# A change to a kernel

A Trainium2 kernel in Tile for eight cores. Each change is traced through the code before it is run; then its result is given, and at the end why.

## The inputs

From the reference program:

~~~python
kernel_name = 'mk_adaln_d1_jaxref_r4_b07c2d'
_drawn_inputs = setup_float32
def setup_float32(seed: int=0):
    np.random.seed(seed)
    _w = jnp.asarray
    def _L0_attn_setup():
        import jax, jax.numpy as jnp
        import numpy as np
        B, P, D = (8, 256, 256)
        H, N = (16, 64)
        key = jax.random.key(0)
        k1, k2, k3 = jax.random.split(key, 3)
        inputs = jax.random.normal(k1, (B, P, D), dtype=jnp.float32)
        w_qkv = jax.random.normal(k2, (H, 3, D, N), dtype=jnp.float32) * 0.05
        w_o = jax.random.normal(k3, (N * H, D), dtype=jnp.float32) * 0.05
        return {'inputs': inputs, 'w_qkv': w_qkv, 'w_o': w_o}
    _L0_attn_in = _L0_attn_setup()
    def _L0_ffn_setup():
        import jax, jax.numpy as jnp
        import numpy as np
        B, S, HID, DFF, E, K = (4, 512, 256, 1024, 8, 512)
        key = jax.random.key(0)
        ks = jax.random.split(key, 4)
        sc_h = 1.0 / np.sqrt(HID)
        sc_f = 1.0 / np.sqrt(DFF)
        return {'x': jax.random.normal(ks[0], (B, S, HID), jnp.float32), 'router_w': jax.random.normal(ks[1], (HID, E), jnp.float32) * sc_h, 'router_b': jnp.zeros((E,), jnp.float32), 'w1': jax.random.normal(ks[2], (E, HID, DFF), jnp.float32) * sc_h, 'b1': jnp.zeros((E, DFF), jnp.float32), 'w2': jax.random.normal(ks[3], (E, DFF, HID), jnp.float32) * sc_f, 'b2': jnp.zeros((E, HID), jnp.float32)}
    _L0_ffn_in = _L0_ffn_setup()
    _L0_c = _w((lambda *s: np.random.randn(*s).astype(np.float32) * 0.05)(8, 256))
    _L0_wmod = _w((lambda *s: np.random.randn(*s).astype(np.float32) * 0.05)(256, 6 * 256) * 256 ** (-0.5))
    _d = {'L0_attn_inputs': _L0_attn_in['inputs'], 'L0_attn_w_qkv': _L0_attn_in['w_qkv'], 'L0_attn_w_o': _L0_attn_in['w_o'], 'L0_ffn_router_w': _L0_ffn_in['router_w'], 'L0_ffn_router_b': _L0_ffn_in['router_b'], 'L0_ffn_w1': _L0_ffn_in['w1'], 'L0_ffn_b1': _L0_ffn_in['b1'], 'L0_ffn_w2': _L0_ffn_in['w2'], 'L0_ffn_b2': _L0_ffn_in['b2'], 'L0_c': _L0_c, 'L0_wmod': _L0_wmod}
    _x0 = _d['L0_attn_inputs']
    _d['L0_attn_inputs'] = jax.random.normal(jax.random.fold_in(jax.random.key(0), 1), (8, 1024, 256), dtype=_x0.dtype)
    del _x0
    return _d
def setup_float32(seed=0):
    import zlib
    import numpy as np
    out = dict(_drawn_inputs(seed))
    spreads = {'L0_ffn_router_b': (0.0, 2.0), 'L0_ffn_b1': (0.0, 2.0), 'L0_ffn_b2': (0.0, 2.0)}
    factors = {'L0_attn_w_qkv': 3.036, 'L0_attn_w_o': 3.014}
    for name, (base, spread) in spreads.items():
        noise = np.random.default_rng([zlib.crc32(name.encode()), seed]).standard_normal(out[name].shape)
        drawn = base * np.exp(spread * noise) if base else spread * noise
        out[name] = jnp.asarray(drawn.astype(out[name].dtype))
    for name, factor in factors.items():
        out[name] = (out[name] * factor).astype(out[name].dtype)
    return out
def setup_inputs():
    return {k: jnp.asarray(v).astype(jnp.bfloat16) for k, v in setup_float32(0).items()}
~~~

## The kernel

This version passes the check below. Parts that the changes do not touch are left out, as marked.

~~~python
import numpy as np
import concourse.bass as bass
import concourse.tile as tile
from concourse import mybir
# ... lines 5 to 10 stand in the diff
GROUPS = [list(range(8))]
MESH = ("core_a", "core_b", "hbm")
D = 256
T = 1024
NT = T // 128
H = 16
N = 64
E = 8
# ... lines 19 to 29 left out
def kernel(tc, ins, outs):
# ... lines 31 to 39 left out
    b2_d = ins["L0_ffn_b2"]
# ... lines 41 to 44 left out
    with ExitStack() as st:
        cpool = st.enter_context(tc.tile_pool(name="const", bufs=1))
        wpool = st.enter_context(tc.tile_pool(name="w", bufs=1))
        work = st.enter_context(tc.tile_pool(name="work", bufs=2))
        ph1 = ExitStack()
        kvp = st.enter_context(tc.tile_pool(name="kv", bufs=1))
        apool = ph1.enter_context(tc.tile_pool(name="attn", bufs=1))
        ptp = ph1.enter_context(tc.tile_pool(name="pt", bufs=8))
        pap = ph1.enter_context(tc.tile_pool(name="pa", bufs=5))
        qtp = ph1.enter_context(tc.tile_pool(name="qt", bufs=4))
        awk = ph1.enter_context(tc.tile_pool(name="awk", bufs=2))
        ps_s = ph1.enter_context(tc.tile_pool(name="ps_s", bufs=3, space=bass.MemoryType.PSUM))
        ps_a = ph1.enter_context(tc.tile_pool(name="ps_a", bufs=1, space=bass.MemoryType.PSUM))
# ... lines 58 to 76 left out
        def load_wq(h0, h1):
            nc.sync.dma_start(out=wq_sb[:, h0:h1].rearrange("p h a n -> p (h a) n"), in_=wqv[:, 3 * h0:3 * h1, :])
# ... lines 79 to 88 left out
        nc.sync.dma_start(out=rb_sb[:], in_=rb_d.rearrange("(o e) -> o e", o=1).broadcast_to([128, E]))
        b1_sb = wpool.tile([128, E, 8], BF16, name="b1_sb")
        b1f = wpool.tile([128, E, 8], F32, name="b1f")
        b2_sb = wpool.tile([128, D], BF16, name="b2_sb")
        nc.sync.dma_start(out=b1_sb[:], in_=b1_d.rearrange("e (p q) -> p e q", q=8))
# ... lines 94 to 96 left out
        w2_sb = wpool.tile([128, E, 8, D], BF16, name="w2_sb")
        for e in range(E):
            nc.sync.dma_start(out=w2_sb[:, e], in_=w2_d[e].rearrange("(p q) d -> p q d", q=8))
        iota_i = cpool.tile([128, 128], I32, name="iota_i")
        iota_p = cpool.tile([128, 1], I32, name="iota_p")
        iota_pf = cpool.tile([128, 1], F32, name="iota_pf")
        iota_b = cpool.tile([128, 128], BF16, name="iota_b")
        ident = cpool.tile([128, 128], BF16, name="ident")
# ... lines 105 to 112 left out
        def silu_c1():
            nc.gpsimd.tensor_copy(c32[:], c_sb[:])
            nc.scalar.activation(sg[:], c32[:], AF.Exp, scale=-1.0)
            nc.gpsimd.tensor_scalar(out=sg[:], in0=sg[:], scalar1=1.0, scalar2=None, op0=ALU.add)
        def silu_c2():
            nc.vector.reciprocal(sg[:], sg[:])
            nc.gpsimd.tensor_tensor(out=sc[:], in0=sg[:], in1=c32[:], op=ALU.mult)
# ... lines 120 to 125 left out
        def mod_columns(b0):
            mps = ps_s.tile([128, 4, 3], F32, name="mps", tag="sps")
# ... lines 128 to 135 left out
        def mod_gate(b, g):
            gps = ps_s.tile([128, D], F32, name="gps", tag="sps")
# ... lines 138 to 144 left out
            nc.vector.tensor_scalar(out=sgn, in0=gps[:], scalar1=0.0, scalar2=2.0, op0=ALU.is_ge, op1=ALU.mult)
            nc.vector.scalar_tensor_tensor(out=g[:], in0=sgn, scalar=-1.0, in1=gps[:], op0=ALU.add, op1=ALU.mult)
# ... lines 147 to 149 left out
        gb = cpool.tile([128, D], F32, name="gb")
# ... lines 151 to 159 left out
        va = kvp.tile([128, NT, H * N], BF16, name="va")
# ... lines 161 to 192 left out
        def proj_half(pr, a, qh, dst, eng=None, ring=False):
# ... lines 194 to 203 left out
            else:
                nc.scalar.copy(dst, pp[:])
        def f_k(pr, qh):
            proj_half(pr, 1, qh, KT[:, pr, qh * 512:(qh + 1) * 512])
        def f_q(pr, qh, eng=None):
            q = qtp.tile([128, 512], BF16, name="qt")
            proj_half(pr, 0, qh, q[:], eng, eng is not None)
            QT[(pr, qh)] = q
        def f_v(g, tp, eng=None):
            vps = (ps_a.tile([128, 2, 4, 64], F32, name="vps", tag="fl") if g else
                   ps_s.tile([128, 2, 4, 64], F32, name="vps", tag="sps"))
# ... lines 215 to 221 left out
            dst = va[:, 2 * tp:2 * tp + 2, 256 * g:256 * g + 256]
            if eng is None:
                with tc.high_priority():
                    nc.vector.tensor_copy(dst, vps[:].rearrange("p t h n -> p t (h n)"))
            else:
                nc.scalar.copy(dst, vps[:].rearrange("p t h n -> p t (h n)"))
# ... lines 228 to 232 left out
        def row_sums(u, half):
            if half == 0:
                accs[u].append(ps_a.tile([128, 512], F32, name="lsum", tag="fl"))
# ... lines 236 to 240 left out
        def scores(cell):
# ... lines 242 to 244 left out
            for kt in (2 * c, 2 * c + 1):
                sps = ps_s.tile([128, 2, 512], F32, name="sps", tag="sps")
                for hd in range(2):
                    p0 = hd * 64
                    nc.tensor.matmul(sps[:, hd, :], lhsT=KT[p0:p0 + 64, pr, kt * 128:(kt + 1) * 128],
                                     rhs=q[p0:p0 + 64, :], start=True, stop=True)
                pt = ptp.tile([128, 2, 512], BF16, name="pt")
                nc.scalar.activation(pt[:], sps[:], AF.Exp, scale=0.125)
                pts[(u, kt)] = pt
        def pair_sum(cell):
            u, c = cell
            if u < 15 or c < 2:
                pa = pap.tile([128, 2, 512], BF16, name="pa")
                eng = nc.vector if c % 2 else nc.gpsimd
                eng.tensor_tensor(out=pa[:], in0=pts[(u, 2 * c)][:], in1=pts[(u, 2 * c + 1)][:], op=ALU.add)
                pas[(u, c)] = pa
        def av(cell):
# ... lines 262 to 271 left out
            if u == 15 and c >= 2:
                if c == 2:
                    accs[u].append(ps_a.tile([128, 512], F32, name="lsum", tag="fl"))
# ... lines 275 to 284 left out
            for kt in (k0, k1):
                for i in range(4):
                    nc.tensor.matmul(acc[32 * i:32 * i + 32, :],
                                     lhsT=va[:, kt, pr * 128 + 32 * i:pr * 128 + 32 * i + 32],
# ... lines 289 to 301 left out
        def finish_sums(u):
            lts[u] = awk.tile([128, 512], F32, name="lt", bufs=1)
            nc.vector.transpose(lts[u][:], accs[u][1][:])
        rls = {}
        def finish_rec(u):
            ltc = lts[u][:].rearrange("p (b c) -> p b c", c=32)
            for h2 in range(2):
                for r in range(2):
                    d = 64 * h2 + 32 * r
                    nc.vector.tensor_tensor(out=lall[d:d + 32, u, :], in0=ltc[64 * h2:64 * h2 + 32, :, 0],
                                            in1=ltc[64 * h2 + 32:64 * h2 + 64, :, 0], op=ALU.add)
            rls[u] = awk.tile([128, 16], F32, name="rl")
            nc.vector.reciprocal(rls[u][:], lall[:, u, :])
        def finish_unit(u):
            pr, qh = units[u]
            acc = accs.pop(u)[0]
            rl = rls.pop(u)
            last = u == 15
            if not last:
                o_sb = osb.pop(u)
            rb = awk.tile([128, 512], F32, name="rb")
            if last:
                for k in range(2):
                    nc.vector.transpose(rb[:, 256 * k:256 * k + 256].rearrange("p (b c) -> p b c", c=32),
                                        rl[:, 8 * k:8 * k + 8].unsqueeze(2).broadcast_to([128, 8, 32]))
                    nc.vector.tensor_tensor(out=cT[:, pr, qh * 512 + 256 * k:qh * 512 + 256 * k + 256],
                                            in0=acc[:, 256 * k:256 * k + 256], in1=rb[:, 256 * k:256 * k + 256],
                                            op=ALU.mult)
                return
            nc.vector.transpose(rb[:].rearrange("p (b c) -> p b c", c=32),
                                rl[:].unsqueeze(2).broadcast_to([128, 16, 32]))
            nc.gpsimd.tensor_tensor(out=cT[:, pr, qh * 512:(qh + 1) * 512], in0=o_sb[:], in1=rb[:], op=ALU.mult)
        n2 = cpool.tile([128, NT, D], BF16, name="n2")
        sco = cpool.tile([128, E, NT], F32, name="sco")
        rbf = cpool.tile([128, E], F32, name="rbf")
        mv2 = cpool.tile([128, NT, 2], F32, name="mv2")
        rs2 = cpool.tile([128, NT], F32, name="rs2")
        def f_wog(prs):
            for pr in prs:
# ... lines 341 to 352 stand in the diff
            nc.gpsimd.tensor_copy(spw[:], sp[:].unsqueeze(3).broadcast_to([128, 2, 3, 128]))
            nc.vector.tensor_scalar(out=triu[:], in0=iota_b[:], scalar1=iota_pf[:], scalar2=None, op0=ALU.is_gt)
            for k, (shift, nb) in enumerate(SHIFTS):
                nc.vector.tensor_scalar(out=jsall[:, k, :], in0=iota_i[:, 0:16], scalar1=shift, scalar2=None,
                                        op0=ALU.logical_shift_left)
        wp2 = cpool.tile([128, 2, 2, E], BF16, name="wp2")
        sw2 = cpool.tile([128, 2, 2, E], BF16, name="sw2")
# ... lines 360 to 364 left out
        def f_wp():
            t1 = work.tile([128, 2, E], F32, name="wpf")
            nc.vector.tensor_tensor(out=t1[:], in0=rw_sb[:], in1=modc[:, 4, :].unsqueeze(2).broadcast_to([128, 2, E]),
                                    op=ALU.mult)
            split(wp2, t1)
            t2 = work.tile([128, 2, E], F32, name="wpf2")
            nc.vector.tensor_tensor(out=t2[:], in0=rw_sb[:], in1=modc[:, 3, :].unsqueeze(2).broadcast_to([128, 2, E]),
                                    op=ALU.mult)
            split(sw2, t2)
        def f_cst():
            cps = ps_s.tile([128, 2, 2, E], F32, name="cstp", tag="sps")
            for k, src in enumerate((wp2, sw2)):
                for j in range(2):
                    nc.tensor.matmul(cps[:, k].rearrange("p a e -> p (a e)"), lhsT=ones[:],
                                     rhs=src[:, j].rearrange("p a e -> p (a e)"), start=(j == 0), stop=(j == 1))
            ct = work.tile([128, 2, 2, E], F32, name="cstt")
            nc.vector.tensor_copy(ct[:], cps[:])
            nc.vector.tensor_tensor(out=cst[:], in0=ct[:, :, 0], in1=ct[:, :, 1], op=ALU.add)
            nc.vector.tensor_tensor(out=cst[:, 1], in0=cst[:, 1], in1=rbf[:], op=ALU.add)
# ... lines 384 to 386 left out
        def f_xt(j):
            tp = ps_s.tile([128, T], BF16, name="xtp", tag="sps")
            for t in range(NT):
                nc.tensor.transpose(tp[:, t * 128:(t + 1) * 128], x_sb[:, t, j:D:2], ident[:])
            xT[j] = half_n2(j)
            nc.vector.tensor_copy(xT[j], tp[:])
        def f_xw():
            xp = ps_s.tile([128, NT, 2, E], F32, name="xwp", tag="sps")
# ... lines 395 to 399 left out
            nc.vector.tensor_tensor(out=xw[:], in0=xw[:], in1=xp[:, :, 1], op=ALU.add)
# ... lines 401 to 403 left out
        def f_wot(j):
            tp = ps_s.tile([128, 8, 128], BF16, name="wtp", tag="sps")
            for pr in range(8):
                nc.tensor.transpose(tp[:, pr, :], wo_sb[:, pr, j:D:2], ident[:])
            woT[j] = half_n2(j).rearrange("p (c k) -> p c k", c=8)
            nc.vector.tensor_copy(woT[j], tp[:])
        def f_wow():
            wp = ps_s.tile([128, 8, 2, E], F32, name="wowp", tag="sps")
# ... lines 412 to 415 left out
            ws = awk.tile([128, 8, E], F32, name="ws", bufs=1)
            nc.vector.tensor_copy(ws[:], wp[:, :, 0])
            nc.vector.tensor_tensor(out=ws[:], in0=ws[:], in1=wp[:, :, 1], op=ALU.add)
            nc.vector.tensor_copy(wo_sb[:, :, D:D + E], ws[:])
            nc.vector.tensor_tensor(out=wo_sb[:, :, D + E:], in0=ws[:], in1=wo_sb[:, :, D:D + E], op=ALU.subtract)
        def x_mm(yps, t):
            for i in range(4):
                nc.tensor.matmul(yps[32 * i:32 * i + 32], lhsT=ident[:, 32 * i:32 * i + 32], rhs=x_sb[:, t, :],
# ... lines 424 to 430 left out
        def out_fin(yps, t):
            nc.vector.tensor_tensor(out=x2[:, t, :], in0=yps[:, 0:D], in1=x_sb[:, t, 0:D], op=ALU.add)
            ln_stats(x2[:, t, :], mv2[:, t, :])
            nc.vector.tensor_tensor(out=xr[:, t, :], in0=yps[:, D:D + E], in1=xw[:, t, :], op=ALU.add)
            nc.vector.tensor_tensor(out=xr[:, t, :], in0=xr[:, t, :], in1=yps[:, D + E:], op=ALU.add)
        def f_out(t):
            yps = ps_s.tile([128, D + 2 * E], F32, name="yps", tag="sps")
            out_mm(yps[:], t, range(8))
            out_fin(yps[:], t)
        def f_router(mid=None):
            ln_rstd(mv2[:], rs2[:])
            lg = work.tile([128, NT, E], F32, name="lg", bufs=1)
            nc.vector.tensor_tensor(out=lg[:], in0=mv2[:, :, 0:1].broadcast_to([128, NT, E]),
                                    in1=cst[:, 0].unsqueeze(1).broadcast_to([128, NT, E]), op=ALU.mult)
            nc.vector.tensor_tensor(out=lg[:], in0=xr[:], in1=lg[:], op=ALU.subtract)
            nc.vector.tensor_tensor(out=lg[:], in0=lg[:], in1=rs2[:].unsqueeze(2).broadcast_to([128, NT, E]),
                                    op=ALU.mult)
            nc.vector.tensor_tensor(out=lg[:], in0=lg[:], in1=cst[:, 1].unsqueeze(1).broadcast_to([128, NT, E]),
                                    op=ALU.add)
            if mid:
                mid()
            mx = work.tile([128, NT], F32, name="mx", bufs=1)
            nc.vector.reduce_max(mx[:], lg[:], axis=AX.X)
            nc.vector.tensor_tensor(out=lg[:], in0=lg[:], in1=mx[:].unsqueeze(2).broadcast_to([128, NT, E]),
                                    op=ALU.subtract)
            nc.scalar.activation(lg[:], lg[:], AF.Exp)
            sm = work.tile([128, NT], F32, name="sm", bufs=1)
            nc.vector.reduce_sum(sm[:], lg[:], axis=AX.X)
            nc.vector.reciprocal(sm[:], sm[:])
            nc.vector.tensor_tensor(out=sco[:].rearrange("p e t -> p t e"), in0=lg[:],
                                    in1=sm[:].unsqueeze(2).broadcast_to([128, NT, E]), op=ALU.mult)
        def f_n2(t0, n):
            for t in range(t0, t0 + n):
                nc.gpsimd.tensor_scalar(out=n2[:, t, :], in0=x2[:, t, :], scalar1=mv2[:, t, 0:1],
                                        scalar2=rs2[:, t:t + 1], op0=ALU.subtract, op1=ALU.mult)
        okb = cpool.tile([128, 17], BF16, name="okb")
        def row_sums_ok():
            src = lall[:, 0:15].rearrange("p u q -> p (u q)")
            ok1 = work.tile([128, 240], F32, name="ok1", bufs=1)
            nc.vector.tensor_scalar(out=ok1[:], in0=src, scalar1=L_MIN, scalar2=None, op0=ALU.is_ge)
            nc.vector.scalar_tensor_tensor(out=ok1[:], in0=src, scalar=L_MAX, in1=ok1[:],
                                           op0=ALU.is_le, op1=ALU.mult)
            with nc.allow_low_precision("counts up to 240 are exact"):
                nc.vector.reduce_sum(okb[:, 16:17], ok1[:], axis=AX.X)
        def row_sums_ok_last():
            ok2 = work.tile([128, 2, 16], F32, name="ok2", bufs=1)
            nc.gpsimd.tensor_scalar(out=ok2[:, 0], in0=lall[:, 15], scalar1=L_MIN, scalar2=None, op0=ALU.is_ge)
            nc.gpsimd.tensor_scalar(out=ok2[:, 1], in0=lall[:, 15], scalar1=L_MAX, scalar2=None, op0=ALU.is_le)
            nc.gpsimd.tensor_tensor(out=okb[:, 0:16], in0=ok2[:, 0], in1=ok2[:, 1], op=ALU.mult)
        def count_ok():
            op = ps_a.tile([128, 17], F32, name="acc")
            nc.tensor.matmul(op[:], lhsT=ones[:], rhs=okb[:], start=True, stop=True)
            tot = work.tile([128, 1], F32, name="oktot", bufs=1)
            ok3 = work.tile([128, 17], F32, name="ok3", bufs=1)
            nc.scalar.activation(ok3[:], op[:], AF.Identity, accum_out=tot[:])
            return tot
        def attention_bad(tot):
            bad = work.tile([128, 1], I32, name="bad", bufs=1)
            nc.vector.tensor_scalar(out=bad[:], in0=tot[:], scalar1=128 * 256 - 0.5, scalar2=None, op0=ALU.is_lt)
            return bad
        def attention_true_max():
            with tc.For_i(0, 8) as i:
                kst = awk.tile([128, T], BF16, name="o_sb")
                vst = awk.tile([128, NT, 128], BF16, name="o_sb")
                wst = awk.tile([128, 2, 128], BF16, name="wst", bufs=1)
                qst = half_n2(0)
                cst_ = half_n2(1)
                nc.vector.tensor_copy(kst[:], KT[:, bass.ds(i, 1), :].rearrange("p o t -> p (o t)"))
                nc.vector.tensor_copy(vst[:], va[:, :, bass.ds(i * 128, 128)])
                nc.vector.tensor_copy(wst[:], wq_sb[:, bass.ds(i * 2, 2), 0, :])
# ... lines 501 to 508 left out
                with tc.For_i(0, NT) as qt:
                    qq = awk.tile([128, 128], BF16, name="qq", bufs=1)
                    nc.vector.tensor_copy(qq[:], qst[:, bass.ds(qt * 128, 128)])
                    oc = ps_a.tile([128, 128], F32, name="acc")
                    for hd in range(2):
                        p0 = 64 * hd
                        sp_ = ps_s.tile([128, T], F32, name="sps", tag="sps")
# ... lines 516 to 518 left out
                        nm = work.tile([128, 1], F32, name="nm")
                        nc.vector.reduce_max(nm[:], sp_[:], axis=AX.X)
                        nc.vector.tensor_scalar(out=nm[:], in0=nm[:], scalar1=-0.125, scalar2=None, op0=ALU.mult)
                        pt = ptp.tile([128, T], BF16, name="pt")
                        l_ = work.tile([128, 1], F32, name="l_")
                        nc.scalar.activation(pt[:], sp_[:], AF.Exp, bias=nm[:], scale=0.125, accum_out=l_[:])
                        nc.vector.reciprocal(l_[:], l_[:])
                        nc.vector.tensor_scalar(out=pt[:], in0=pt[:], scalar1=l_[:], scalar2=None, op0=ALU.mult)
                        tp = ps_s.tile([128, T], BF16, name="tp", tag="sps")
                        for kt in range(NT):
                            nc.tensor.transpose(tp[:, kt * 128:(kt + 1) * 128], pt[:, kt * 128:(kt + 1) * 128], ident[:])
                        pT = ptp.tile([128, T], BF16, name="pt")
                        nc.scalar.copy(pT[:], tp[:])
# ... lines 532 to 535 left out
                    nc.vector.tensor_copy(cst_[:, bass.ds(qt * 128, 128)], oc[:])
                nc.vector.tensor_copy(cT[:, bass.ds(i, 1), :].rearrange("p o t -> p (o t)"), cst_)
            with tc.For_i(0, NT) as t:
                ct = awk.tile([128, 8, 128], BF16, name="o_sb")
                nc.vector.tensor_copy(ct[:], cT[:, :, bass.ds(t * 128, 128)])
                yps = ps_s.tile([128, D + 2 * E], F32, name="yps", tag="sps")
# ... lines 542 to 544 left out
                nc.vector.tensor_copy(xt, x_sb[:, bass.ds(t, 1), 0:D].rearrange("p o d -> p (o d)"))
                nc.vector.tensor_tensor(out=xt, in0=xt, in1=yps[:, 0:D], op=ALU.add)
                nc.vector.tensor_copy(x2[:, bass.ds(t, 1), :].rearrange("p o d -> p (o d)"), xt)
                mvt = work.tile([128, 2], F32, name="mvt")
                ln_stats(xt, mvt[:])
                nc.vector.tensor_copy(mv2[:, bass.ds(t, 1), :].rearrange("p o d -> p (o d)"), mvt[:])
                xrt = work.tile([128, E], F32, name="xrt")
                nc.vector.tensor_copy(xrt[:], xw[:, bass.ds(t, 1), :].rearrange("p o d -> p (o d)"))
                nc.vector.tensor_tensor(out=xrt[:], in0=xrt[:], in1=yps[:, D:D + E], op=ALU.add)
                nc.vector.tensor_tensor(out=xrt[:], in0=xrt[:], in1=yps[:, D + E:], op=ALU.add)
                nc.vector.tensor_copy(xr[:, bass.ds(t, 1), :].rearrange("p o d -> p (o d)"), xrt[:])
            f_router()
        ALLENG = {mybir.EngineType.PE, mybir.EngineType.DVE, mybir.EngineType.Activation, mybir.EngineType.Pool}
        fill = {i: [] for i in range(64)}
# ... lines 559 to 562 left out
        fill[0] += [later_half]
        fill[1] += [lambda: f_k(0, 1), lambda: f_v(0, 2), lambda: f_v(0, 3)]
        fill[10] += [lambda: f_js()]
        due = []
        for u, (pr, qh) in enumerate(units):
            if u:
                due.append((4 * u - 2, need("q", pr, qh)))
# ... lines 570 to 573 left out
        due.sort(key=lambda d: d[0])
        slot = 1
        for d, (f, a) in due:
            slot = max(slot + 1, d - 8)
            assert slot <= d, (slot, d, f, a)
            fill[slot].append(lambda f=f, a=a: f(*a))
        fill[16] += [lambda: mod_gate(2, ga)]
        fill[20] += [lambda: mod_columns(3)]
# ... lines 582 to 589 stand in the diff
        fill[41] += [lambda: f_wow()]
        fill[43] += [lambda: f_xt(0)]
        fill[45] += [lambda: f_xt(1)]
        fill[47] += [lambda: f_xw()]
        for t in range(4):
            fill[52 + 2 * t] += [lambda t=t: f_out(t)]
        def prewarm(n):
            wt = ps_s.tile([128, 128], F32, name="wt", tag="sps")
            for k in range(n):
                nc.tensor.matmul(wt[:], lhsT=ones[:], rhs=ones[:], start=True, stop=True)
        with tc.manual_schedule(engines=ALLENG):
# ... lines 601 to 603 left out
            nc.gpsimd.tensor_copy(iota_b[:], iota_i[:])
            nc.gpsimd.tensor_copy(iota_pf[:], iota_p[:])
            prewarm(44)
            nc.vector.memset(b2_sb[:], 0.0)
            nc.vector.tensor_scalar(out=ident[:], in0=iota_b[:], scalar1=iota_pf[:], scalar2=None, op0=ALU.is_equal)
# ... lines 609 to 619 left out
            prewarm(4)
            ln1_ev(0, tps)
            f_q(0, 0, nc.scalar)
            ln1_stats((6, 7))
            ln1_rstd(1)
            f_k(0, 0)
            f_v(0, 0, nc.scalar)
            f_v(0, 1, nc.scalar)
# ... lines 628 to 634 stand in the diff
                    f()
                if i + 1 < 64:
                    scores(cells[i + 1])
                pair_sum(cells[i])
                if cells[i][1] == 2 and i > 4:
                    finish_unit(cells[i][0] - 1)
                av(cells[i])
                if cells[i][1] == 0 and i:
# ... lines 643 to 645 left out
                if i == 62:
                    yp = {}
                    for t in (4, 5):
                        yp[t] = ps_s.tile([128, D + 2 * E], F32, name="yps", tag="sps")
                        x_mm(yp[t][:], t)
                        out_mm(yp[t][:], t, range(6), True)
                if i == 63:
                    for t in (4, 5):
                        out_mm(yp[t][:], t, (6,), True)
            yp[6] = ps_s.tile([128, D + 2 * E], F32, name="yps", tag="sps")
            yp[7] = ps_a.tile([128, D + 2 * E], F32, name="yps7", tag="fl")
            for t in (6, 7):
                x_mm(yp[t][:], t)
                out_mm(yp[t][:], t, range(7), True)
        with tc.manual_schedule(engines=ALLENG):
            row_sums_ok_last()
            for t in range(4, 8):
                out_mm(yp[t][:], t, (7,), True)
                stt = work.tile([128, 6], F32, name="bnst", bufs=4)
                nc.vector.bn_stats(stt[:], yp[t][:, 0:D])
                nc.vector.reduce_sum(xr[:, t, :], yp[t][:, D:D + 2 * E].rearrange("p (a e) -> p e a", a=2), axis=AX.X)
                nc.vector.bn_aggr(mv2[:, t, :], stt[:])
                nc.scalar.copy(x2[:, t, :], yp[t][:, 0:D])
            tot = count_ok()
            bad = []
            f_router(lambda: bad.append(attention_bad(tot)))
            (bad,) = bad
        badv = nc.values_load(bad[0:1, 0:1], min_val=0, max_val=1)
        with tc.If(badv > 0, preferred_fallthrough_block=False):
            attention_true_max()
        ph1.close()
        ovf = st.enter_context(tc.tile_pool(name="ovf", bufs=1))
        ps_m = st.enter_context(tc.tile_pool(name="ps_m", bufs=7, space=bass.MemoryType.PSUM))
        bpool = st.enter_context(tc.tile_pool(name="moe", bufs=1))
# ... lines 680 to 696 stand in the diff
                th = work.tile([128, nb], F32, name=f"thr{nb}")
                nc.vector.tensor_tensor(out=th[:].bitcast(I32), in0=js,
                                        in1=prefix[:].bitcast(I32).broadcast_to([128, nb]), op=ALU.bitwise_or)
                thr = th[:]
            fill()
            mk = work.tile([128, 16, 64], BF16, name="mk", bufs=1)
            nc.vector.tensor_tensor(out=mk[:, 0:nb], in0=rall.unsqueeze(1).broadcast_to([128, nb, 64]),
                                    in1=thr.unsqueeze(2).broadcast_to([128, nb, 64]), op=ALU.is_ge)
            fill()
            return mk, thr, nb
        def search_cnt(mk, thr, nb):
            cps = ps_m.tile([128, nb, 4], F32, name="cps", tag="cps", bufs=1)
            for k in range(16):
                nc.tensor.matmul(cps[:], lhsT=ones[:], rhs=mk[:, 0:nb, 4 * k:4 * k + 4], start=(k == 0), stop=(k == 15))
            return cps, thr, nb
        def search_b(cps, thr, nb, fill=nothing):
            cnt = work.tile([128, nb], F32, name=f"cnt{nb}")
            nc.vector.reduce_sum(cnt[:], cps[:], axis=AX.X)
            fill()
            sel = work.tile([128, nb], F32, name=f"sel{nb}")
            nc.vector.scalar_tensor_tensor(out=sel[:], in0=cnt[:], scalar=KSEL - 0.5, in1=thr,
                                           op0=ALU.is_ge, op1=ALU.mult)
            fill()
            p2 = work.tile([128, 1], F32, name="prefix", bufs=3)
            nc.vector.reduce_max(p2[:], sel[:], axis=AX.X)
            fill()
            return p2
        def warm(n):
            wt = ps_m.tile([128, 512], F32, name="wt", tag="m")
            for k in range(n):
                nc.tensor.matmul(wt[:], lhsT=ident[:], rhs=w1_sb[:, 0, 0, 0:512], start=True, stop=True)
        def share(prefix, name):
            thrs = cpool.tile([128, 8, 1], F32, name="thrs" + name)
            myt = cpool.tile([128, 1], F32, name="myt" + name)
            nc.vector.tensor_copy(myt[:], prefix[:])
# ... lines 732 to 737 stand in the diff
            prefix = search_b(*pend)
        thrc = share(prefix, "c")
        rounds = SHIFTS[3:]
        mkp = search_mk(prefix, *rounds.pop(0))
        mask = cpool.tile([128, E, NT], BF16, name="mask")
        nc.vector.tensor_tensor(out=mask[:], in0=sco[:], in1=thrc, op=ALU.is_ge)
        pps = ps_m.tile([128, E, NT], F32, name="pps", tag="m")
        nc.tensor.matmul(pps[:], lhsT=triu[:], rhs=mask[:], start=True, stop=False, skip_group_check=True)
        for s in range(1, NT):
            nc.tensor.matmul(pps[:, :, s:], lhsT=ones[:], rhs=mask[:, :, :NT - s], start=False, stop=(s == NT - 1),
                             skip_group_check=True)
        pend = search_cnt(*mkp)
        pos = cpool.tile([128, E, NT], F32, name="pos")
        nc.vector.tensor_scalar(out=pos[:], in0=mask[:], scalar1=-4096.0, scalar2=4096.0, op0=ALU.mult, op1=ALU.add)
        nc.vector.tensor_tensor(out=pos[:], in0=pos[:], in1=pps[:], op=ALU.add)
        warm(4)
        S = bpool.tile([128, NT, E, 128], BF16, name="S")
        ST = bpool.tile([128, E, T], BF16, name="ST")
        gT = bpool.tile([128, 2, E, 128], BF16, name="gT")
        h1 = bpool.tile([128, E, 8, 128], BF16, name="h1")
        eo = bpool.tile([128, E, D], BF16, name="eo")
        gm = cpool.tile([128, NT, E, 2], BF16, name="gm")
# ... lines 760 to 762 left out
        fin = [bpool.tile([128, n, D], BF16, name=f"fin{c}") for c, (t0, n) in enumerate(CH)]
        recv = [(KT, va)[t0 // 4][:, :, (t0 % 4) * D:(t0 % 4 + n) * D].rearrange("p r (t d) -> p r t d", t=n)
                for t0, n in CH]
        posx = {}
        def expand(t):
            posx[t] = KT[:, t, :].rearrange("p (e m) -> p e m", e=E)
            src = pos[:, :, t:t + 1].broadcast_to([128, E, 128])
            if t % 2 == 0:
                nc.scalar.copy(posx[t], src)
            else:
                nc.gpsimd.tensor_copy(posx[t], src)
        def gather(t):
            nc.vector.tensor_tensor(out=S[:, t], in0=iota_b[:].unsqueeze(1).broadcast_to([128, E, 128]), in1=posx[t],
                                    op=ALU.is_equal)
            for j in range(2):
                for eh in range(2):
                    nc.tensor.matmul(gp[eh][j][:], lhsT=n2[:, t, j::2], rhs=S[:, t, 4 * eh:4 * eh + 4, :],
                                     start=(t == 0), stop=(t == NT - 1))
        def gather_ev(eh):
            nc.scalar.activation(gT[:, 0, 4 * eh:4 * eh + 4, :], gp[eh][0][:], AF.Identity,
# ... lines 783 to 827 stand in the diff
        nc.gpsimd.tensor_scalar(out=iota128[:], in0=iota_b[:, 1:NT + 1], scalar1=float(CAP), scalar2=None, op0=ALU.mult)
        ni = work.tile([128, 1], I32, name="ni", bufs=1)
        def extra_rounds():
            cp = ps_m.tile([128, E, NT], F32, name="cp", tag="m")
            nc.tensor.matmul(cp[:], lhsT=ones[:], rhs=mask[:], start=True, stop=True)
            yield
            ce = work.tile([128, E], F32, name="ce", bufs=1)
            nc.vector.reduce_sum(ce[:], cp[:], axis=AX.X)
            yield
            cm = work.tile([128, 1], F32, name="cm", bufs=1)
            nc.vector.reduce_max(cm[:], ce[:], axis=AX.X)
            yield
            nr = work.tile([128, NT], F32, name="nr", bufs=1)
            nc.vector.tensor_scalar(out=nr[:], in0=iota128[:], scalar1=cm[:], scalar2=None, op0=ALU.is_lt)
            yield
            ns = work.tile([128, 1], F32, name="ns", bufs=1)
# ... lines 844 to 846 left out
        def overflow(nrv):
            posr = ovf.tile([128, E, NT], F32, name="posr")
            nc.vector.tensor_copy(posr[:], pos[:])
            with tc.For_i(0, nrv):
                nc.vector.tensor_scalar(out=posr[:], in0=posr[:], scalar1=-float(CAP), scalar2=None, op0=ALU.add)
                with tc.For_i(0, E) as e:
                    def flat(ap):
                        return ap.rearrange("p o t -> p (o t)")
                    pe = ovf.tile([128, NT], F32, name="pe")
                    nc.vector.tensor_copy(pe[:], flat(posr[:, bass.ds(e, 1), :]))
                    gme = ovf.tile([128, NT, 2], BF16, name="gme")
# ... lines 858 to 865 stand in the diff
                    nc.vector.tensor_copy(w2e[:], w2_sb[:, bass.ds(e, 1)].rearrange("p o q d -> p (o q) d"))
                    S2 = ovf.tile([128, NT, 128], BF16, name="S2")
                    for t in range(NT):
                        nc.vector.tensor_scalar(out=S2[:, t, :], in0=iota_b[:], scalar1=pe[:, t:t + 1], scalar2=None,
                                                op0=ALU.is_equal)
                    g2 = ovf.tile([128, 2, 128], BF16, name="g2")
                    for j in range(2):
                        gp2 = ps_m.tile([128, 128], F32, name="gp2", tag="m")
# ... lines 874 to 876 left out
                        nc.vector.tensor_scalar(out=g2[:, j, :], in0=gp2[:], scalar1=modc[:, 4, j:j + 1],
                                                scalar2=modc[:, 3, j:j + 1], op0=ALU.mult, op1=ALU.add)
                    gsp2 = ps_m.tile([128, 2], F32, name="gsp2", tag="m")
                    for t in range(NT):
                        nc.tensor.matmul(gsp2[:], lhsT=S2[:, t, :], rhs=gme[:, t, :], start=(t == 0), stop=(t == NT - 1))
                    gs2 = ovf.tile([128, 1], F32, name="gs2")
                    nc.vector.reduce_sum(gs2[:], gsp2[:], axis=AX.X)
                    h2 = ovf.tile([128, 8, 128], BF16, name="h2")
                    for q in range(8):
                        hp2 = ps_m.tile([128, 128], F32, name="hp2", tag="m")
                        for j in range(2):
                            nc.tensor.matmul(hp2[:], lhsT=w1e[:, j, q::8], rhs=g2[:, j, :], start=(j == 0), stop=(j == 1))
# ... lines 889 to 896 stand in the diff
                    st2 = ps_m.tile([128, T], BF16, name="st2", tag="m")
                    for t in range(NT):
                        nc.tensor.transpose(st2[:, t * 128:(t + 1) * 128], S2[:, t, :], ident[:])
                    ST2 = ovf.tile([128, T], BF16, name="ST2")
                    nc.scalar.copy(ST2[:], st2[:])
                    for k in range(4):
                        yo2 = ps_m.tile([128, 2, D], F32, name="yo2", tag="m")
# ... lines 904 to 906 left out
                        nc.vector.tensor_tensor(out=x2[:, 2 * k:2 * k + 2, :], in0=yo2[:], in1=x2[:, 2 * k:2 * k + 2, :],
                                                op=ALU.add)
        gp = [[ps_m.tile([128, 4, 128], F32, name=f"gp{j}", tag="m") for j in range(2)] for eh in range(2)]
# ... lines 910 to 913 left out
        def emit_one():
            if todo:
                gather(todo.pop(0))
            next(extra, None)
        emit_one()
        emit_one()
        p = search_b(*pend, emit_one)
        mkp = search_mk(p, *rounds.pop(0), emit_one)
        while todo:
            emit_one()
        for _ in extra:
            pass
# ... lines 926 to 947 stand in the diff
        from concourse.replica_groups import get_dma_mask_from_physical, logical_to_physical_core_id
        from concourse.libnrt import PhysicalAddress
        ov = out.rearrange("r (p t) d -> p r t d", p=128)
# ... lines 951 to 960 stand in the diff
                    base = arm.logical - me
                    phys = [logical_to_physical_core_id(base + r, arm.node_id_4) for r in range(8)]
                    root = PhysicalAddress.from_phys(phys[0])
                    if me:
                        cc.remote_dma(recv[c][:, me], fin[c][:], remote_sem=cc.sems[c], pid=root.pnc,
                                      routing_id=root.rid,
                                      dma_engine_mask=get_dma_mask_from_physical(phys[me], phys[0]))
# ... lines 968 to 974 left out
~~~

## The check

Each version is built for the chip and then run in the instruction-level simulator with its race detector on. The run must end, and the outputs must be finite and agree with the reference within bounds. A version can fail by a data race, a semaphore race, a deadlock, NaN or inf, wrong values, a read of memory that it has not written, or a refusal by the build. The simulator fills memory that was never written with NaN and refuses most reads of bytes that still belong to an earlier tile. Tile gives a tile its slot at its first write; tiles of one tag take their slots in the order in which the code first writes them, while other ready work may be reordered; a deadlock over slots is found when the kernel is built.

## Change 1, to the kernel above

~~~diff
--- before.py
+++ after.py
@@ -5,6 +5,7 @@
 F32 = mybir.dt.float32
 BF16 = mybir.dt.bfloat16
 I32 = mybir.dt.int32
+I16 = mybir.dt.int16
 AF = mybir.ActivationFunctionType
 ALU = mybir.AluOpType
 AX = mybir.AxisListType
@@ -341,12 +342,6 @@
                 nc.vector.tensor_tensor(out=wo_sb[:, pr, 0:D], in0=wo_sb[:, pr, 0:D], in1=ga[:], op=ALU.mult)
         SHIFTS = [(26, 16), (22, 16), (19, 8), (16, 8), (13, 8), (10, 8), (7, 8), (4, 8), (0, 16)]
         jsall = cpool.tile([128, len(SHIFTS), 16], I32, name="jsall")
-        b1T = cpool.tile([128, 128], BF16, name="b1T")
-        def f_b1t():
-            nc.gpsimd.memset(b1T[:], 0.0)
-            bp = ps_s.tile([64, 128], BF16, name="bp", tag="sps")
-            nc.tensor.transpose(bp[:], b1_sb[:].rearrange("p e q -> p (e q)"), ident[:])
-            nc.vector.tensor_copy(b1T[0:64, :], bp[:])
         def f_js():
             nc.gpsimd.tensor_copy(b1f[:], b1_sb[:])
             nc.gpsimd.tensor_copy(rbf[:], rb_sb[:])
@@ -582,8 +577,8 @@
         for k in range(4):
             fill[21 + 2 * k] += [lambda k=k: f_wog((2 * k, 2 * k + 1))]
         fill[26] += [lambda: mod_gate(5, gb)]
+        fill[27] += [lambda: nc.vector.tensor_tensor(out=b2_sb[:], in0=b2_sb[:], in1=gb[:], op=ALU.mult)]
         fill[28] += [lambda: f_wp()]
-        fill[31] += [lambda: f_b1t()]
         fill[33] += [lambda: f_cst()]
         fill[36] += [lambda: f_wot(0)]
         fill[38] += [lambda: f_wot(1)]
@@ -628,7 +623,7 @@
             ln1_norm(1)
             prewarm(4)
             scores(cells[0])
-        nc.sync.dma_start(out=b2_sb[0:E, :], in_=b2_d[:, :])
+        nc.sync.dma_start(out=b2_sb[0:2 * E, :], in_=b2_d[:, :].unsqueeze(1).broadcast_to([E, 2, D]))
         with tc.manual_schedule(engines={mybir.EngineType.PE, mybir.EngineType.DVE}):
             for i in range(64):
                 for f in fill[i]:
@@ -680,17 +675,29 @@
         moe_sched = tc.manual_schedule(engines=ALLENG)
         moe_sched.__enter__()
         rcv = cpool.tile([128, 8, NT], F32, name="rcv")
+        gtok = bpool.tile([128, T], BF16, name="gtok")
         from concourse.kernels.custom_comms import mesh
         mesh.tile_mesh_alltoall_device(tc, rcv[:], sco[:], replica_groups=GROUPS)
         f_n2(0, 8)
-        selb = bpool.tile([128, E, 128], BF16, name="selb")
-        nc.gpsimd.tensor_scalar(out=selb[:], in0=iota_b[:, 0:E].unsqueeze(2).broadcast_to([128, E, 128]),
-                                scalar1=iota_pf[:], scalar2=None, op0=ALU.is_equal)
         rall = rcv[:].rearrange("p r t -> p (r t)")
+        rhx = va[:, 1, :].rearrange("p (r n) -> p r n", n=16)
+        nc.scalar.copy(rhx, rall.bitcast(BF16)[:, 1::2].unsqueeze(2).broadcast_to([128, 64, 16]))
+        nc.gpsimd.memset(gtok[:], 0.0)
         def nothing():
             pass
         def search_mk(prefix, shift, nb, fill=nothing):
             js = jsall[:, SHIFTS.index((shift, nb)), 0:nb]
+            if prefix is not None and shift >= 16:
+                th = work.tile([128, nb], I16, name=f"thh{nb}")
+                nc.vector.tensor_tensor(out=th[:], in0=js.bitcast(I16)[:, 1::2],
+                                        in1=prefix[:].bitcast(I16)[:, 1:2].broadcast_to([128, nb]), op=ALU.bitwise_or)
+                thr = th[:].bitcast(BF16)
+                fill()
+                mk = va[:, 0, :].rearrange("p (r n) -> p r n", n=16)
+                nc.vector.tensor_tensor(out=mk[:, :, 0:nb], in0=rhx[:, :, 0:nb],
+                                        in1=thr.unsqueeze(1).broadcast_to([128, 64, nb]), op=ALU.is_ge)
+                fill()
+                return mk.rearrange("p r n -> p n r"), thr, nb
             if prefix is None:
                 thr = js.bitcast(F32)
             else:
@@ -732,6 +739,7 @@
             mesh.tile_mesh_allgather_device(tc, thrs[:], myt[:], "R p f -> S p R f", replica_groups=GROUPS)
             return thrs[:].rearrange("p e o -> p (e o)").unsqueeze(2).broadcast_to([128, E, NT])
         prefix = None
+        warm(6)
         for k, r in enumerate(SHIFTS[:3]):
             pend = search_cnt(*search_mk(prefix, *r))
             warm(6)
@@ -783,45 +791,59 @@
                                  bias=modc[:, 3, 0:1], scale=modc[:, 4, 0:1])
             nc.vector.tensor_scalar(out=gT[:, 1, 4 * eh:4 * eh + 4, :], in0=gp[eh][1][:], scalar1=modc[:, 4, 1:2],
                                     scalar2=modc[:, 3, 1:2], op0=ALU.mult, op1=ALU.add)
-        def scatter_matrix(e):
+        def scatter_matrix(e, dve=False):
             sp_t = ps_m.tile([128, T], BF16, name="sp_t", tag="m")
             for t in range(NT):
                 nc.tensor.transpose(sp_t[:, t * 128:(t + 1) * 128], S[:, t, e, :], ident[:])
-            nc.scalar.copy(ST[:, e, :], sp_t[:])
+            if dve:
+                nc.vector.tensor_copy(ST[:, e, :], sp_t[:])
+            else:
+                nc.scalar.copy(ST[:, e, :], sp_t[:])
         def ffn1(e):
+            evs = []
             for qg in range(2):
                 hp = ps_m.tile([128, 4, 128], F32, name="hp", tag="m")
-                if qg == 0:
-                    nc.tensor.matmul(hp[:], lhsT=b1T[:], rhs=ident[:, 8 * e:8 * e + 4].unsqueeze(2).broadcast_to([128, 4, 128]),
-                                     start=True, stop=False, skip_group_check=True)
                 for q4 in range(4):
                     q = qg * 4 + q4
                     for j in range(2):
                         nc.tensor.matmul(hp[:, q4, :], lhsT=w1_sb[:, e, j, q::8], rhs=gT[:, j, e, :],
-                                         start=(qg == 1 and j == 0), stop=(j == 1), skip_group_check=True)
-                if qg == 0:
-                    nc.vector.tensor_scalar_max(h1[:, e, 0:4, :], hp[:], 0.0)
-                else:
-                    for q4 in range(4):
-                        nc.scalar.activation(h1[:, e, 4 + q4, :], hp[:, q4, :], AF.Relu, bias=b1f[:, e, 4 + q4:5 + q4])
-        def gates(thre):
+                                         start=(j == 0), stop=(j == 1))
+                for q4 in range(4):
+                    q = qg * 4 + q4
+                    if qg == 0:
+                        evs.append(lambda hp=hp, q=q: nc.vector.tensor_scalar(
+                            out=h1[:, e, q, :], in0=hp[:, q, :], scalar1=b1f[:, e, q:q + 1], scalar2=0.0, op0=ALU.add,
+                            op1=ALU.max))
+                    else:
+                        nc.scalar.activation(h1[:, e, q, :], hp[:, q4, :], AF.Relu, bias=b1f[:, e, q:q + 1])
+            return evs
+        def gates_a(thre):
             mg = work.tile([128, E, NT], F32, name="mg", bufs=1)
             nc.vector.tensor_tensor(out=mg[:], in0=sco[:], in1=thre, op=ALU.is_ge)
             nc.vector.tensor_tensor(out=mg[:], in0=mg[:], in1=sco[:], op=ALU.mult)
             mgv = mg[:].rearrange("p e t -> p t e")
             nc.vector.tensor_copy(gm[:, :, :, 0], mgv)
             nc.vector.tensor_tensor(out=gm[:, :, :, 1], in0=mgv, in1=gm[:, :, :, 0], op=ALU.subtract)
+        def gates_b():
             gp = ps_m.tile([128, E, 2], F32, name="gsp", tag="m")
             for e in range(E):
                 for t in range(NT):
                     nc.tensor.matmul(gp[:, e, :], lhsT=S[:, t, e, :], rhs=gm[:, t, e, :], start=(t == 0),
                                      stop=(t == NT - 1))
             nc.vector.reduce_sum(gs[:], gp[:], axis=AX.X)
+            gt = ps_m.tile([128, T], BF16, name="gt", tag="m")
+            for t in range(NT):
+                nc.tensor.transpose(gt[0:2 * E, t * 128:(t + 1) * 128], gm[:, t].rearrange("p e k -> p (e k)"), ident[:])
+            nc.scalar.copy(gtok[0:2 * E, :], gt[0:2 * E, :])
+        def combine(yp, t, es):
+            for e in es:
+                nc.tensor.matmul(yp[:], lhsT=ST[:, e, t * 128:(t + 1) * 128], rhs=eo[:, e, :], start=(e == 0), stop=False)
+            if E - 1 in es:
+                nc.tensor.matmul(yp[:], lhsT=gtok[:, t * 128:(t + 1) * 128], rhs=b2_sb[:], start=False, stop=True)
         def ffn2(e):
             ep = ps_m.tile([128, D], F32, name="ep", tag="m")
             for q in range(8):
-                nc.tensor.matmul(ep[:], lhsT=h1[:, e, q, :], rhs=w2_sb[:, e, q, :], start=(q == 0), stop=False)
-            nc.tensor.matmul(ep[:], lhsT=selb[:, e, :], rhs=b2_sb[:], start=False, stop=True)
+                nc.tensor.matmul(ep[:], lhsT=h1[:, e, q, :], rhs=w2_sb[:, e, q, :], start=(q == 0), stop=(q == 7))
             nc.vector.scalar_tensor_tensor(out=eo[:, e, :], in0=ep[:], scalar=gs[:, e:e + 1], in1=gb[:],
                                            op0=ALU.mult, op1=ALU.mult)
         iota128 = work.tile([128, NT], F32, name="iota128", bufs=1)
@@ -858,8 +880,6 @@
                     nc.vector.tensor_copy(gme[:], gm[:, :, bass.ds(e, 1), :].rearrange("p t o k -> p t (o k)"))
                     b1e = ovf.tile([128, 8], F32, name="b1e")
                     nc.vector.tensor_copy(b1e[:], flat(b1f[:, bass.ds(e, 1), :]))
-                    se = ovf.tile([128, 128], BF16, name="se")
-                    nc.vector.tensor_copy(se[:], flat(selb[:, bass.ds(e, 1), :]))
                     w1e = ovf.tile([128, 2, DFF], BF16, name="w1e")
                     nc.vector.tensor_copy(w1e[:], w1_sb[:, bass.ds(e, 1)].rearrange("p o j f -> p (o j) f"))
                     w2e = ovf.tile([128, 8, D], BF16, name="w2e")
@@ -889,8 +909,7 @@
                         nc.scalar.activation(h2[:, q, :], hp2[:], AF.Relu, bias=b1e[:, q:q + 1])
                     ep2 = ps_m.tile([128, D], F32, name="ep2", tag="m")
                     for q in range(8):
-                        nc.tensor.matmul(ep2[:], lhsT=h2[:, q, :], rhs=w2e[:, q, :], start=(q == 0), stop=False)
-                    nc.tensor.matmul(ep2[:], lhsT=se[:], rhs=b2_sb[:], start=False, stop=True)
+                        nc.tensor.matmul(ep2[:], lhsT=h2[:, q, :], rhs=w2e[:, q, :], start=(q == 0), stop=(q == 7))
                     eo2 = ovf.tile([128, D], BF16, name="eo2")
                     nc.vector.scalar_tensor_tensor(out=eo2[:], in0=ep2[:], scalar=gs2[:], in1=gb[:],
                                                    op0=ALU.mult, op1=ALU.mult)
@@ -926,22 +945,35 @@
         gather_ev(0)
         gather_ev(1)
         for e in range(E):
-            ffn1(e)
+            evs = ffn1(e)
+            def evict():
+                if evs:
+                    evs.pop(0)()
             if mkp:
                 pend = search_cnt(*mkp)
-            scatter_matrix(e)
+            else:
+                while evs:
+                    evict()
+            scatter_matrix(e, e in (5, 7))
             if mkp:
-                p = search_b(*pend)
+                evict()
+                p = search_b(*pend, evict)
                 mkp = None
                 if rounds:
-                    mkp = search_mk(p, *rounds.pop(0))
+                    mkp = search_mk(p, *rounds.pop(0), evict)
                 else:
                     thre = share(p, "e")
+                while evs:
+                    evict()
             if e == 1:
                 nrv = nc.values_load(ni[0:1, 0:1], min_val=0, max_val=7)
-        gates(thre)
+            if e == 6:
+                gates_a(thre)
+        gates_b()
         for e in range(E):
             ffn2(e)
+        yp0 = ps_m.tile([128, D], F32, name="yp", tag="m")
+        combine(yp0, 0, range(E - 1))
         with tc.If(nrv > 0, preferred_fallthrough_block=False):
             overflow(nrv)
         moe_sched.__exit__(None, None, None)
@@ -951,10 +983,12 @@
         with tc.collective(replica_groups=GROUPS, shared_outs=recv, sems=NCH) as cc:
             for c, (t0, TC) in enumerate(CH):
                 for t in range(t0, t0 + TC):
-                    yp = ps_m.tile([128, D], F32, name="yp", tag="m")
-                    for e in range(E):
-                        nc.tensor.matmul(yp[:], lhsT=ST[:, e, t * 128:(t + 1) * 128], rhs=eo[:, e, :],
-                                         start=(e == 0), stop=(e == E - 1))
+                    if t:
+                        yp = ps_m.tile([128, D], F32, name="yp", tag="m")
+                        combine(yp, t, range(E))
+                    else:
+                        yp = yp0
+                        combine(yp, t, (E - 1,))
                     nc.vector.tensor_tensor(out=fin[c][:, t - t0, :], in0=yp[:], in1=x2[:, t, :], op=ALU.add)
                 for arm in tc.SwitchCoreId([mybir.EngineType.Pool, mybir.EngineType.SP], n=256):
                     me = arm.logical % 8
~~~

### Trace

1. The hunks in order.
   - A dtype name `I16`.
   - `b1T` and `f_b1t` go (cpool, one `sps` tile), with `fill[31]`. `fill[27]` scales `b2_sb` by `gb`.
   - The `b2_sb` DMA now fills 16 rows, each expert twice.
   - `selb` goes. `gtok` [128,1024] BF16 enters bpool, and `va[:, 1]` and `va[:, 0]` become `rhx` and `mk` for a 16-bit search path.
   - `warm(6)` is added before the search.
   - `scatter_matrix` may evict on VectorE. `ffn1` drops the bias matmul and returns deferred evictions. `gates` splits, and `gt` (tag `m`) and `combine` are new. `ffn2` drops its bias matmul.
   - `overflow` drops `se`.
   - The expert loop interleaves evictions, and `yp0` stays open across the `If`.
   - The final loop uses `combine`.

2. Removed names. `b1T` is read only by the old `ffn1`, and `selb` only by the old `ffn2` and `se`; each reader is removed. `b1f`, the new bias source, is written in `f_js` by `nc.gpsimd.tensor_copy(b1f[:], b1_sb[:])` at `fill[10]`. `gtok` takes 2048 bytes per partition and `selb` took 8·128·2 = 2048, so bpool is level; `b1T` frees 256 bytes and the `thh` tiles take tens of bytes.

3. `b2_sb`. `nc.vector.memset(b2_sb[:], 0.0)` covers 128 rows, the DMA covers rows 0 to 15, and `fill[27]` multiplies after `mod_gate(5, gb)` of `fill[26]` ends in a write of `g[:]`. Are all rows finite? Rows 16 to 127 are 0·gb = 0. Does the DMA have matching sides? The destination is [16,256] and the source [8,2,256]: 4096 elements each, and flat order puts row 2e+k on expert e. A repeated source is allowed by the Trainium skill (DMA: Bandwidth & Descriptors), which says a source may repeat. The differing dim split leaves a question only for the builder; the printed lines show no refusal. This stays a residual risk.

4. High-half search values. `SHIFTS` gives 26, 22, 19, 16 for the first four rounds. The first has `prefix is None` and keeps fp32. For 22, nb = 16: `js.bitcast(I16)` is [128,32], and `[:, 1::2]` gives 16 high halves. Prefix has only bits 26 and up, so the or of high halves is exact. Is comparing a truncated score with `thr` the same as comparing the full score? Scores are positive softmax values and `thr` has zero low 16 bits; x ≥ thr holds exactly when trunc(x) ≥ thr. In `search_b`, `in1=thr` is BF16 and `sel` F32, so the prefix keeps its 32-bit form with a zero low half. At shift 13 the old path resumes with `prefix[:].bitcast(I32)`. Values agree.

5. Shapes of the path. `va[:, 0, :]` holds 1024 elements = 64·16. `mk[:, :, 0:nb]` is [128,64,nb], and the return view is [128,16,64]; `search_cnt` reads `mk[:, 0:nb, 4 * k:4 * k + 4]`, k = 0, 7, 15 giving columns 0–3, 28–31, 60–63, all written for n < nb. With nb = 8 columns 8 to 15 are never read. `rhx` is written whole by `nc.scalar.copy` from the received scores; BF16 to fp32 to BF16 loses nothing.

6. Could `va` still be needed, or be hit by a remote write? Its attention readers come earlier in the code, including `attention_true_max`, and kvp is not the closed `ph1`. `expand` uses `KT`, not `va`. `recv` places later chunks in `va`. A peer sends only after its combine, which needs its `share(p, "e")`, and that gather takes this core's final prefix, reached through every `va` round. So the sends follow the last read of `rhx` and `mk` by data. Reuse of `mk` between rounds goes through `search_b`, which needs the counts from PE's read of `mk`. Closed.

7. Rounds. `SHIFTS[3:]` has six: 16 popped before the mask, 13 after the second `emit_one`. Then e = 0, 1, 2, 3 pop 10, 7, 4, 0, and e = 4 finds none and sets `thre`. `gates_a(thre)` at e = 6 comes after it. Is `evs` fully drained? Four lambdas: one `evict()` plus three fills inside `search_b` make four; the else branch loops until empty. The lambdas bind `hp` and `q`, and `e` is local to each `ffn1` call. At qg = 0, `hp[:, q, :]` has q = 0 to 3. Every element of `h1` is written.

8. `hp` accumulation. Each q4 runs j = 0 with start and j = 1 with stop before the next q4. The Trainium skill on PSUM says `first_mm` clears bits, not data, over the bank; finished columns keep their sums. VectorE's `op0=ALU.add, op1=ALU.max` on a PSUM source with a [128,1] F32 scalar is a legal form. All four matmul pairs of a tile precede its evictions in code, so no reader meets a later writer there.

9. `gt` and `gtok`. `gm[:, t]` flattened is [128,16], transposed to `gt[0:16, ...]`; t = 0, 3, 7 give columns 0–127, 384–511, 896–1023, a 2048-byte row in all, one bank. The copy reads only rows 0 to 15. The memset on GpSimd clears the other rows of `gtok` first, in SBUF. Row 2e+k holds the hi or lo gate and meets the doubled row 2e+k of `b2_sb`: the sum is gate·b2·gb, the old bias term. Tokens beyond capacity also have their gates in `gm`, so dropping `se` in `overflow` neither loses nor doubles the bias; masked candidates below `thre` have gate zero.

10. Slots of tag `m`, seven. In the loop at most `hp`, `hp`, `sp_t` are open per trip and all drain in VectorE or ScalarE order. After it: `gsp`, `gt`, eight `ep`, `yp`. `ep` eviction needs `gs`, reduced earlier on VectorE; `gt` needs only `gm`. No cycle. `yp0` is then held through `overflow`, whose 17 tiles per trip must fit six slots. Does the held slot block them? At most a few are open together, each evicted straight away, and slots come from the free ones. Closed.

11. `yp0` accumulation. `combine(yp0, 0, range(E - 1))` does e = 0 to 6 with start at 0. After the `If`, `(E - 1,)` adds e = 7 and the `gtok` matmul with stop. Matmuls inside `overflow` write other banks, so by the per-bank zero region its bits survive. `overflow` changes `x2`, not `ST` or `eo`, and `x2` is added afterwards. For t ≥ 1 `combine(yp, t, range(E))` is whole.

12. Does `gates_a` moved ahead of e = 7 hang VectorE? It waits for the `share(p, "e")` gather emitted at e = 4, which needs only earlier work on every core. The e = 7 evictions wait behind it; nothing in that gather needs them. `warm(6)` reads `w1_sb` and `ident`, both loaded already.

13. Weighing. No fault follows from the printed lines. The riskiest new access is the reuse of `va[:, 0]` and `va[:, 1]` under the later remote receives, closed by the final `share(p, "e")`. The unequal dim split of the `b2_sb` DMA is the leading residual doubt. The forecast is a pass.

Verdict before the run: it passes the check (chance of passing: 81 in 100).

### Result

The version deadlocked.

~~~text
concourse.bass_interp.DeadlockException: Deadlock detected!
Tile gp2_4278 (needed by I-4230, BassTileConditionalBlock from kernel.py::977) is waiting for a slot of tag 'm' of pool 'ps_m' (bufs=7); only 1 of that tag's slots is held (by yp_4222), but this control-flow block can't start until as many are free as its body uses.
If the tiles on a line above must be live at the same time, raise bufs= for their tag or give some of them another tag.
Core 0, ins I-4385, InstTensorTensor from kernel.py::992 deadlocked waiting for instruction I-4367, InstTensorTensor from kernel.py::926 to complete in instruction I-4385
Core 0, ins I-4386, BassTileSwitchBlock from kernel.py::993 deadlocked waiting for instruction I-4385, InstTensorTensor from kernel.py::992 to complete in instruction I-4386
Core 0, ins I-4740, InstMatmult from kernel.py::840 deadlocked waiting for instruction I-4377, InstMatmult from kernel.py::924 to start in instruction I-4740
Core 0, ins I-4741, InstMatmult from kernel.py::840 deadlocked waiting for instruction I-4377, InstMatmult from kernel.py::924 to start in instruction I-4741
Core 0, ins I-4741, InstMatmult from kernel.py::840 deadlocked waiting for instruction I-4740, InstMatmult from kernel.py::840 to start in instruction I-4741
Core 0, ins I-4742, InstMatmult from kernel.py::840 deadlocked waiting for instruction I-4741, InstMatmult from kernel.py::840 to start in instruction I-4742
Core 0, ins I-4744, InstMatmult from kernel.py::840 deadlocked waiting for instruction I-4743, Inst
~~~

## Trying a fix

The message says that `gp2_4278`, needed by the conditional block I-4230, waits for a slot of tag 'm' (bufs=7). One slot is held, by `yp_4222`, which is `yp0`. The added lines allocate `yp0` from that tag and write it in `combine(yp0, 0, range(E - 1))` before the `If`; its reader, the `fin` add, comes after. By the message, this block can't start until as many slots of tag 'm' are free as its body uses. `overflow` has 17 tiles of tag 'm' (2 `gp2`, `gsp2`, 8 `hp2`, `ep2`, `st2`, 4 `yo2`), so it uses all seven, and six are free. Step 10 counted tiles open together instead. The listing of waiting instructions is cut. The repair can hold `yp0` outside 'm'. PSUM's eight banks are taken, seven by 'm' and one by `cps`; `cps` is idle once the search ends.

~~~diff
--- before.py
+++ after.py
@@ -973,5 +973,5 @@
         for e in range(E):
             ffn2(e)
-        yp0 = ps_m.tile([128, D], F32, name="yp", tag="m")
+        yp0 = ps_m.tile([128, D], F32, name="yp0", tag="cps", bufs=1)
         combine(yp0, 0, range(E - 1))
         with tc.If(nrv > 0, preferred_fallthrough_block=False):
~~~

The last `cps` tile is read by `search_b` at e = 4, before `yp0` is first written, and no printed line of `overflow` uses that tag. All seven slots of 'm' can then be free at the `If`. `yp0` needs 1024 bytes per partition, within the 2 KiB bank that `cps` already occupies, so PSUM does not grow. The remaining risk is a second fault hidden by the deadlock, such as the reuse of `va`, the doubled `b2_sb` rows, or the group left open across the block. Chance of passing: 86 in 100.

The patched version passed the check.

The run confirms that with `yp0` in the `cps` slot the block gets its slots, and that no second fault was hidden behind the deadlock under this check. The message already settles the body's need: with one slot of seven held, six were free and not enough, so the body uses all seven. The run does not prove the other hunks one by one; the patched version was not run on a chip. The patch cures the fault and gives up nothing: the early sum stays ahead of the `If`. No other printed place needs mending.

## Why change 1 failed

The deciding rule comes from the message: a control-flow block "can't start until as many are free as its body uses". Tile treats an `If` as one discrete unit, so slots that come free inside the block do not help it to start.

Before the change the final loop made its `yp` tiles after the `If`, and each was summed and evicted there. No tile of tag `m` was open when the block was due, so all seven slots could be free. The new sum can be released only by a reader behind the block, which closes the cycle.

On a chip. The build stops while the instructions are being ordered, so no program exists and nothing reaches a chip.

The trace in hindsight. Step 10 went wrong. It asked the right question, whether `yp0` held through `overflow` blocks its tiles, and closed it with "At most a few are open together, each evicted straight away, and slots come from the free ones." That assumes that slots handed out tile by tile inside the block are enough for it to start. The printed code showed the risk: `yp0` is first written before the `If`, and its only reader, the add into `fin`, stands after it.

The step's "17 tiles per trip" holds for the printed lines, and they cover six names, all of tag `m`. With so many tiles to share them out among, the body could be expected to use every slot of the tag, which is the number to set against the six left free. Step 13 carried the error into "No fault follows from the printed lines" and its forecast of a pass, and named the dim split of the `b2_sb` DMA as the leading doubt; the patched version keeps that line and passes.

To carry over. When a change keeps a pool tile open across a Tile `If`, compare the slots of its tag left free with what the whole block needs before it starts, not with what is live at one moment inside it.
